# Rebalancing the fast path: x splitting, input checks, pair batches and output tiles moved between engines and phases

A Trainium2 kernel in raw Bass, reviewed for correctness before it was run.

## The reference

~~~python
import numpy as np
import jax
import jax.numpy as jnp
def _softmax(x, axis=-1):
    return jax.nn.softmax(x, axis=axis)
def _gelu(x):
    return jax.nn.gelu(x, approximate=True)
def _silu(x):
    return jax.nn.silu(x)
def _sigmoid(x):
    return jax.nn.sigmoid(x)
def _layernorm(x, axis=-1, eps=1e-05):
    m = jnp.mean(x, axis=axis, keepdims=True)
    v = jnp.var(x, axis=axis, keepdims=True)
    return (x - m) / jnp.sqrt(v + eps)
def _scatter_add(tgt, idx, src, axis=0):
    return tgt.at[idx].add(src)
def _segment_sum(src, seg, n):
    return jax.ops.segment_sum(src, seg, n)
kernel_name = 'mk_adj_resnorm_d2_adj_r2_8957dd'
def setup_inputs(seed: int=0):
    np.random.seed(seed)
    _w = jnp.asarray
    def _rec_inputs():
        import jax
        import jax.numpy as jnp
        _gk = jax.random.key(seed)
        x = -0.0004776 + 1.001 * jax.random.normal(jax.random.fold_in(_gk, 1), (1354, 512), jnp.float32)
        _w = (1.0 + jnp.arange(1354, dtype=jnp.float32)) ** (-0.5)
        _w = _w / _w.mean()
        _pij = jnp.clip(0.0014771 * _w[:, None] * _w[None, :], 0.0, 1.0)
        _a = jax.random.uniform(jax.random.fold_in(_gk, 2), (1354, 1354)) < _pij
        _a = jnp.logical_or(_a, jnp.eye(1354, dtype=bool))
        _af = _a.astype(jnp.float32)
        adj = _af
        return (x, adj)
    x, adj = _rec_inputs()
    def _L0_gnn_setup():
        import jax, jax.numpy as jnp
        import numpy as np
        N, H, E, HEADS = (1500, 512, 10000, 8)
        DK = H // HEADS
        key = jax.random.key(seed)
        k1, k2, k3, k4 = jax.random.split(key, 4)
        inst_feature = jax.random.normal(k1, (N, H), dtype=jnp.float32)
        rel_pair_index = jax.random.randint(k2, (E, 2), 0, N, dtype=jnp.int64)
        agg = jnp.zeros((N, N), dtype=jnp.float32)
        agg = agg.at[rel_pair_index[:, 0], rel_pair_index[:, 1]].set(1.0)
        agg = agg.at[jnp.arange(N), jnp.arange(N)].set(1.0)
        std = float(np.sqrt(2.0 / (H + DK)))
        Wq = jax.random.normal(k3, (H, H), dtype=jnp.float32) * std
        Wk = jax.random.normal(k4, (H, H), dtype=jnp.float32) * std
        bq = jnp.zeros((H,), dtype=jnp.float32)
        bk = jnp.zeros((H,), dtype=jnp.float32)
        return {'inst_feature': inst_feature, 'aggregator_matrix': agg, 'rel_pair_index': rel_pair_index, 'Wq': Wq, 'bq': bq, 'Wk': Wk, 'bk': bk}
    _L0_gnn_all = _L0_gnn_setup()
    _L0_gnn_in = {k: v for k, v in _L0_gnn_all.items() if k in ('rel_pair_index', 'Wq', 'bq', 'Wk', 'bk')}
    del _L0_gnn_all
    def _L1_gnn_setup():
        import jax, jax.numpy as jnp
        import numpy as np
        N = 4096
        D_IN = 512
        D_OUT = 512
        key = jax.random.key(seed)
        k1, k2, k3, k4 = jax.random.split(key, 4)
        features = jax.random.normal(k1, (N, D_IN), dtype=jnp.float32)
        adj = jax.random.uniform(k2, (N, N), dtype=jnp.float32)
        W = jax.random.normal(k3, (D_OUT, D_IN), dtype=jnp.float32) * (1.0 / np.sqrt(D_IN))
        b = jax.random.normal(k4, (D_OUT,), dtype=jnp.float32) * 0.01
        return {'features': features, 'adj': adj, 'W': W, 'b': b}
    _L1_gnn_all = _L1_gnn_setup()
    _L1_gnn_in = {k: v for k, v in _L1_gnn_all.items() if k in ('W', 'b')}
    del _L1_gnn_all
    return {'x': x, 'adj': adj, 'L0_gnn_rel_pair_index': _L0_gnn_in['rel_pair_index'], 'L0_gnn_Wq': _L0_gnn_in['Wq'], 'L0_gnn_bq': _L0_gnn_in['bq'], 'L0_gnn_Wk': _L0_gnn_in['Wk'], 'L0_gnn_bk': _L0_gnn_in['bk'], 'L1_gnn_W': _L1_gnn_in['W'], 'L1_gnn_b': _L1_gnn_in['b']}
def reference(x, adj, L0_gnn_rel_pair_index, L0_gnn_Wq, L0_gnn_bq, L0_gnn_Wk, L0_gnn_bk, L1_gnn_W, L1_gnn_b):
    import jax
    import jax.numpy as jnp
    def _L0_gnn_ref(inst_feature, aggregator_matrix, rel_pair_index, Wq, bq, Wk, bk):
        import jax, jax.numpy as jnp
        import numpy as np
        N, H, E, HEADS = (1500, 512, 10000, 8)
        DK = H // HEADS
        n = inst_feature.shape[0]
        sub = rel_pair_index[:, 0]
        obj = rel_pair_index[:, 1]
        q = (inst_feature[sub] @ Wq.T + bq).reshape(-1, HEADS, DK)
        k = (inst_feature[obj] @ Wk.T + bk).reshape(-1, HEADS, DK)
        att = ((q * k).sum(-1) / np.sqrt(DK)).T.astype(inst_feature.dtype)
        scores = jnp.zeros((HEADS, n, n), dtype=inst_feature.dtype)
        scores = scores.at[:, sub, obj].set(att)
        mask = (1.0 - aggregator_matrix).astype(bool)
        scores = jnp.where(mask[None], -jnp.inf, scores)
        di = jnp.arange(n)
        scores = scores.at[:, di, di].set(1e-07)
        attn = jax.nn.softmax(scores, axis=2)
        aggregator_factor = attn.sum(axis=0) / HEADS
        return aggregator_factor @ inst_feature
    def _L1_gnn_ref(features, adj, W, b):
        import jax, jax.numpy as jnp
        import numpy as np
        N = 4096
        D_IN = 512
        D_OUT = 512
        agg = adj @ features
        out = jnp.einsum('nd,od->no', agg, W) + b
        return jax.nn.relu(out)
    x = _layernorm(x + _L0_gnn_ref(x, adj, L0_gnn_rel_pair_index, L0_gnn_Wq, L0_gnn_bq, L0_gnn_Wk, L0_gnn_bk), axis=-1)
    x = _layernorm(x + _L1_gnn_ref(x, adj, L1_gnn_W, L1_gnn_b), axis=-1)
    return x
_drawn_inputs = setup_inputs
def setup_inputs(seed=0):
    import zlib
    import numpy as np
    out = dict(_drawn_inputs(seed))
    spreads = {'L0_gnn_bq': (0.0, 2.0), 'L0_gnn_bk': (0.0, 2.0)}
    factors = {'L0_gnn_Wq': 96.706, 'L0_gnn_Wk': 200.0, 'L1_gnn_b': 8.0}
    for name, (base, spread) in spreads.items():
        noise = np.random.default_rng([zlib.crc32(name.encode()), seed]).standard_normal(out[name].shape)
        drawn = base * np.exp(spread * noise) if base else spread * noise
        out[name] = jnp.asarray(drawn.astype(out[name].dtype))
    for name, factor in factors.items():
        out[name] = (out[name] * factor).astype(out[name].dtype)
    return out
~~~

## The kernel before

This version passed the check below.

Parts that the change does not touch are left out, as marked.

~~~python
import numpy as np
import concourse.bass as bass
from concourse import mybir
from contextlib import ExitStack
F32 = mybir.dt.float32
F16 = mybir.dt.float16
I32 = mybir.dt.int32
ALU = mybir.AluOpType
ACT = mybir.ActivationFunctionType
AX = mybir.AxisListType
N = 1354
D = 512
E = 10000
HEADS = 8
DK = D // HEADS
P = 128
DT = D // P
KT = -(-N // P)
KREM = N - (KT - 1) * P
EP, EC = 125, 80
assert EP * EC == E
EPS = 1e-5
DIAG = 1e-7
BIG = 3e38
GT = 11
GS = (N - P) // (GT - 1) + 1
GP = N - (GT - 1) * GS
assert GP <= P and GP >= GS
CHUNKS = [(c, min(512, N - c)) for c in range(0, N, 512)]
STAGES = 4
HALF = 64
SLOTS = HALF - 1
XS = 1024.0
AS = 32.0
WS = 256.0
YS = AS * WS
ALPHA = float(np.exp(np.float32(-DIAG)))
ALPHA1 = float(-np.expm1(-DIAG))
X_SQ_MAX = 3600.0
W_SQ_MAX = 5e4
DEG_MAX = 90.0
V_SQ_MAX = 3e9
BATCHES = [(0, 70), (70, EC)]
WARM = 13
CATCH_UP = 6
PREFIX_AT = 8
AT = [2, 5, 9, 20, 23, 26, 40, 48]
ZB = 4
ZDEG, ZMEAN, ZVAR, ZROOT = range(D, D + 4)
ZW = D + 4
C32 = 4 * P + 1
C16 = N + P + EP + HALF + P
G1 = 6
def krows(k):
    return P if k < KT - 1 else KREM
class Steps:
    def __init__(self, sem):
        self.sem, self.base, self.n = sem, 0, 0
    def did(self, ins):
        self.n += 1
        ins.then_inc(self.sem, 1)
    def wait(self, eng):
        eng.wait_ge(self.sem, self.base + self.n)
def general_path(nc, flag, flag_ready, x, xT, adj, adjT, pairs, wqT, bq, wkT, bk, wT, b, x2d, out):
    ctx = ExitStack()
    with ctx:
        def sb(name, shape, dt=F32):
            return ctx.enter_context(nc.sbuf_tensor("g_" + name, shape, dt))
        def sem(name):
            return ctx.enter_context(nc.semaphore("g_" + name))
# ... lines 71 to 78 left out
        ones_row = sb("ones_row", [1, P])
        pair_i = sb("pair_i", [EP, 2 * EC], I32)
        pair_f = sb("pair_f", [EP, 2, EC])
        neg = sb("neg", [EP, 2, EC])
        one_sub = sb("one_sub", [EP, EC, GP], F16)
        one_obj = sb("one_obj", [EP, 2, N], F16)
        zero16 = sb("zero16", [EP, GP], F16)
# ... lines 86 to 106 left out
        psum = ctx.enter_context(nc.psum_tensor("g_psum", [P, 8, 512], F32))
# ... lines 108 to 151 left out
        LOADS = 10
# ... lines 153 to 229 left out
        def _(pe):
            def body():
# ... lines 232 to 244 left out
                with pe.Fori(0, GT) as i:
# ... lines 246 to 256 left out
                    with pe.Fori(0, EC // 2) as c2:
                        for u in range(2):
                            pe.wait_ge(obj_ready, i * EC + c2 * 2 + (u + 1))
                            for c, w in CHUNKS:
                                last = nc.tensor.matmul(even[0:GP, c:c + w], one_sub[:, bass.ds(c2 * 2 + u, 1), :].rearrange("p o n -> p (o n)"),
# ... lines 262 to 320 left out
        def _(act):
            def body():
# ... lines 323 to 330 left out
                with act.Fori(0, GT) as i:
# ... lines 332 to 338 left out
                    for h in range(HEADS):
                        act.wait_ge(s_ok, i * HEADS + (h + 1))
                        nc.scalar.activation(p_t[:, :], s_t[:, :], ACT.Exp, bias=sm[:, 0:1],
                                             accum_out=sm[:, 1:2]).then_inc(p_ok, 1)
                    act.wait_ge(fT_ps, i + 1)
                    for g in range(3):
# ... lines 345 to 370 left out
        def _(dve):
            def body():
                step = Steps(chain)
                def link(ins):
                    step.did(ins)
                    step.wait(dve)
                dve.wait_ge(loaded, 16 * LOADS)
                dve.wait_ge(consts, 6)
# ... lines 379 to 384 left out
                for n, (free, count) in enumerate(starts):
                    nc.vector.memset(token[:, n:n + 1], 0.0).then_inc(free, count)
                before = step.n
                with dve.Fori(0, GT) as i:
                    step.base, step.n = i * PER1, before
                    nc.vector.tensor_tensor(one_sub[:, :, :],
                                            pair_f[:, 0, :].unsqueeze(2).to_broadcast([EP, EC, GP]),
                                            iota16[0:EP, None, 0:GP].to_broadcast([EP, EC, GP]),
                                            ALU.is_equal).then_inc(sub_ready, 1)
                    with dve.Fori(0, EC // 2) as c2:
                        for u in range(2):
                            dve.wait_ge(obj_free, i * EC + c2 * 2 + (u + 1))
                            nc.vector.tensor_scalar(one_obj[:, u, :], iota16[0:EP, :],
                                                    pair_f[:, 1, bass.ds(c2 * 2 + u, 1)], None,
                                                    ALU.is_equal).then_inc(obj_ready, 1)
                    dve.wait_ge(tile_in, 32 * i + 32)
                    link(nc.vector.tensor_scalar(on_diag[:, :], col_row[:, :], 0.0, None, ALU.is_equal))
# ... lines 402 to 408 left out
                    step.did(nc.vector.tensor_scalar(edge[:, :], even[0:GP, :], 1.0, None, ALU.min))
                    step.wait(dve)
                    nc.vector.scalar_tensor_tensor(edge[:, :], on_diag[:, :], 0.5, edge[:, :],
                                                   ALU.is_lt, ALU.mult).then_inc(em_used, 1)
# ... lines 413 to 442 left out
                    nc.vector.tensor_scalar(y_t[:, :], z_t[:, :], mv[:, 0:1], sm[:, 6:7],
                                            ALU.subtract, ALU.mult).then_inc(y_ok, 1)
                    assert step.n - before == PER1, step.n - before
                step = Steps(chain2)
                with dve.Fori(0, GT) as i:
# ... lines 448 to 452 left out
                    step.did(nc.vector.bn_stats(st[:, :], z_t[:, :]))
                    step.wait(dve)
                    nc.vector.tensor_copy(sm[:, 7:8], st[:, 0:1])
                    step.did(nc.vector.bn_aggr(mv[:, :], st[:, :]))
                    step.wait(dve)
                    nc.vector.tensor_scalar(sm[:, 4:5], mv[:, 1:2], EPS, None, ALU.add).then_inc(var2_ok, 1)
                    dve.wait_ge(std2_ok, i + 1)
                    step.did(nc.vector.reciprocal(sm[:, 6:7], sm[:, 5:6]))
                    step.wait(dve)
                    dve.wait_ge(y2_out, 16 * i + 16)
                    nc.vector.tensor_scalar(y_t[:, :], z_t[:, :], mv[:, 0:1], sm[:, 6:7],
                                            ALU.subtract, ALU.mult).then_inc(y2_ok, 1)
                    assert step.n == PER2, step.n
            v = flagged(dve)
# ... lines 467 to 473 left out
def fast_path(nc, flag, x, adj, adjT, diag, pairs, wqT, bq, wkT, bk, wT, b, const32, const16, zrows, out):
    ctx = ExitStack()
    with ctx:
        def sb(name, shape, dt=F32):
            return ctx.enter_context(nc.sbuf_tensor("f_" + name, shape, dt))
        def sem(name):
            return ctx.enter_context(nc.semaphore("f_" + name))
# ... lines 481 to 571 left out
        psum = ctx.enter_context(nc.psum_tensor("f_psum", [P, 8, 512], F32))
# ... lines 573 to 699 left out
        DEG_BANK = 6
        A_BANK = [4, 5, 6, 7, 0, 1]
        BLOCKS = [(2 * r + d, c) for r in range(2) for c in range(3) for d in range(2)]
        Y_BANK = [A_BANK[i % 6] for i in range(KT)]
        R_BANK = [2 + i % 2 for i in range(KT)]
        block = ctx.enter_context(nc.Block())
        @block.sync
        def _(sp):
            sp.dma_start(pair_i[:, :], pairs.rearrange("(p c) t -> p (c t)", p=EP)).then_inc(pairs_in, 16)
            for k in range(KT):
                r = krows(k)
                sp.dma_start(x32[0:r, k, :], x[k * P:k * P + r, :]).then_inc(x_in[k], 16)
                if k >= STAGES:
                    sp.wait_ge(a16_ok, k - STAGES + 1)
                    sp.wait_ge(adj_checked, k - STAGES + 1)
                if k == 0:
                    sp.dma_start(adj32[0][:, 0:G1 * P], adjT[0:P, 0:G1 * P]).then_inc(adj_first_in, 16)
                    sp.dma_start(adj32[0][:, G1 * P:N], adjT[0:P, G1 * P:N]).then_inc(adj_in[0], 16)
                else:
                    sp.dma_start(adj32[k % STAGES][0:r, :], adjT[k * P:k * P + r, :]).then_inc(adj_in[k % STAGES], 16)
            sp.dma_start(w32, wT.rearrange("(t p) n -> p t n", p=P)).then_inc(w_in, 16)
            sp.dma_start(c32[:, :], const32).then_inc(const_in, 16)
            sp.dma_start(c16[:, :], const16).then_inc(const_in, 16)
            sp.wait_ge(bt_zero, 1)
            for s in (SLOTS, HALF + SLOTS):
# ... lines 725 to 733 left out
            sp.wait_ge(a16_ok, KT)
            sp.wait_ge(adj_checked, KT)
            sp.dma_start(wqk[:, 0, :, :], wqT.rearrange("(t p) n -> p t n", p=P)).then_inc(wqk_in, 16)
            sp.dma_start(wqk[:, 1, :, :], wkT.rearrange("(t p) n -> p t n", p=P)).then_inc(wqk_in, 16)
# ... lines 738 to 744 left out
        def _(pool):
            g = nc.gpsimd
            g.memset(bt[:, :], 0.0).then_inc(bt_zero, 1)
            pool.wait_ge(look_ok, 1)
            for n, (c0, c1) in enumerate(BATCHES):
                for c in range(c0, c1):
                    g.indirect_dma_start(looked[:, c:c + 1], None,
                                         adj.rearrange("a (b o) -> (a b) o", o=1),
                                         bass.IndirectOffsetOnAxis(look_i[:, c:c + 1], 0)).then_inc(looked_in[n], 16)
            pool.wait_ge(index_ok, 1)
            pool.wait_ge(slot_ps, 1)
# ... lines 756 to 762 left out
            rows(zs[:, :], zrows, 0, zs_in)
            rows(a_col, adjT, 0, acol_in)
            for i in range(KT):
                r = krows(i)
                pool.wait_ge(r_copied, i + 1)
                g.tensor_tensor(x2[0:r, i, :], x2[0:r, i, :], r_sb[0:r, i % 3, :], ALU.add).then_inc(x2_fixed, 1)
        @block.scalar
        def _(act):
            s = nc.scalar
            did = Steps(act_chain)
            def link(ins):
                did.did(ins)
                did.wait(act)
            act.wait_ge(act_start, 1)
            did.did(s.activation(sd[:, 0:1], half[:, :], ACT.Square))
            def high_x(k):
                if k < KT:
                    r = krows(k)
                    act.wait_ge(x_in[k], 16)
                    s.activation(x16[0:r, 0, k, :], x32[0:r, k, :], ACT.Identity, scale=XS).then_inc(x_hi, 1)
            high_x(0)
            act.wait_ge(adj_first_in, 16)
            s.activation(a16[:, 0, 0:G1 * P], adj32[0][:, 0:G1 * P], ACT.Identity).then_inc(a16_first, 1)
            act.wait_ge(small_ok, 1)
            high_x(1)
            high_x(2)
            def check_adj(k):
                r = krows(k)
                act.wait_ge(adj_in[k % STAGES], 16 * (k // STAGES + 1))
                if k:
                    act.wait_ge(adj_checked, k)
                link(s.activation(square[0:r, :], adj32[k % STAGES][0:r, :], ACT.Square, bias=half[0:r, :]))
                s.activation(square[0:r, :], square[0:r, :], ACT.Square, bias=quarter[0:r, :],
                             accum_out=adj_off[0:r, k:k + 1]).then_inc(adj_checked, 1)
            for k in range(KT - STAGES):
                check_adj(k)
                high_x(k + 3)
            high_x(KT - 1)
            act.wait_ge(w_in, 16)
            s.activation(w16[:, 0, :, :], w32, ACT.Identity, scale=WS).then_inc(w_hi, 1)
            act.wait_ge(coef_ok, 2)
            def share(i):
                r = krows(i)
                if i >= 2:
                    act.wait_ge(z_ok, i - 1)
                s.activation(tx[0:r, i % 2, :], x32[0:r, i, :], ACT.Identity, scale=gb[0:r, i:i + 1]).then_inc(tx_ok, 1)
            def root(i):
                r = krows(i)
                act.wait_ge(var_ok, i + 1)
                s.activation(sd[0:r, i % 4:i % 4 + 1], z[0:r, i % ZB, ZVAR:ZVAR + 1], ACT.Sqrt, bias=eps26[0:r, :],
                             scale=1.0 / YS ** 2).then_inc(sd_ok, 1)
            def high(i):
                r = krows(i)
                act.wait_ge(x2_ok, i + 1)
                s.activation(x216[0:r, 0, i, :], x2[0:r, i, :], ACT.Identity, scale=XS / YS).then_inc(x2_hi, 1)
            share(0)
            for i in range(KT):
                if i + 1 < KT:
                    share(i + 1)
                root(i)
                if i >= 1:
                    high(i - 1)
            high(KT - 1)
            for k in range(KT - STAGES, KT):
                check_adj(k)
            act.wait_ge(adj_checked, KT)
            for k in range(KT):
                r = krows(k)
                link(s.activation(square[0:r, 0:D], x32[0:r, k, :], ACT.Square, accum_out=x_sq[0:r, k:k + 1]))
            act.wait_ge(small_in, 48)
            link(s.activation(square[0:2, 0:N // 2], diag_sb[:, :], ACT.Square, bias=one1[0:2, :],
                              accum_out=seen[0:2, 6:7]))
            s.activation(square[:, :].bitcast(F16)[:, 0:DT * D], w16[:, 0, :, :].rearrange("p t n -> p (t n)"),
                         ACT.Square, accum_out=seen[:, 2:3]).then_inc(checks, 1)
            def agg_high(n):
                t, c = BLOCKS[n]
                c0, w = CHUNKS[c]
                act.wait_ge(agg_ps, n + 1)
                if n == 0:
                    did.wait(act)
                s.activation(agg16[:, 0, t, c0:c0 + w], psum[:, A_BANK[n % 6], 0:w], ACT.Identity,
                             scale=AS / XS).then_inc(agg_hi, 1)
            def edge_xT():
                act.wait_ge(xsoT_ps, 1)
                s.activation(xsoT[:, :, :], psum[:, 3, :].rearrange("p (t n) -> p t n", n=HALF),
                             ACT.Identity).then_inc(xsoT_ok, 1)
            def edge_k():
                act.wait_ge(qk_ps, 1)
                for t in range(DT):
                    last = s.activation(kb[:, t, :], psum[:, 2, 256 + t * HALF:256 + (t + 1) * HALF], ACT.Identity,
                                        bias=bqk[:, 1, t:t + 1])
                last.then_inc(kb_ok, 1)
# ... lines 855 to 857 left out
            def edge_share():
                act.wait_ge(coefe_ok, 1)
                s.activation(txe[:, :], xs[:, :], ACT.Identity, scale=sm[:, 3:4]).then_inc(txe_ok, 1)
            def edge_root():
                act.wait_ge(ze_ok, 1)
                s.activation(sde[:, :], mve[:, 1:2], ACT.Sqrt, bias=eps1[:, :],
                             scale=1.0 / XS ** 2).then_inc(sde_ok, 1)
            def edge_dT():
                act.wait_ge(dT_ps, 1)
                s.activation(dT16[:, 0, :, :], psum[:, 2, :].rearrange("p (t n) -> p t n", n=P),
                             ACT.Identity).then_inc(dT_hi, 1)
            def edge_v():
                act.wait_ge(v_ok, 1)
                s.activation(square[:, 0:D], vv[:, :], ACT.Square, accum_out=seen[:, 5:6]).then_inc(vsq_ok, 1)
            def root2(i):
                r = krows(i)
                act.wait_ge(var2_ok, i + 1)
                s.activation(sd[0:r, i % 4:i % 4 + 1], z[0:r, i % ZB, ZVAR:ZVAR + 1], ACT.Sqrt,
                             bias=epsy[0:r, :]).then_inc(sd2_ok, 1)
            def copy_r(i):
                r = krows(i)
                act.wait_ge(r_ps, i + 1)
                if i >= 3:
                    act.wait_ge(x2_fixed, i - 2)
                s.activation(r_sb[0:r, i % 3, :], psum[0:r, R_BANK[i], :], ACT.Identity).then_inc(r_copied, 1)
            def normal(i):
                r = krows(i)
# ... lines 885 to 913 left out
        def _(dve):
            v = nc.vector
            did = Steps(chain)
            def link(ins):
                did.did(ins)
                did.wait(dve)
            v.memset(half[:, :], -0.5).then_inc(act_start, 1)
            v.memset(ones1[:, :], 1.0).then_inc(ones_ok, 1)
            v.memset(warm, 0.0).then_inc(warm_ok, 1)
            for t, value in ((quarter, -0.25), (one1, -1.0), (eps26, EPS * (XS / YS) ** 2),
                             (eps1, EPS), (epsy, EPS * YS ** 2), (adj_off, 0.0), (x_sq, 0.0), (seen, 0.0),
                             (deg, 0.0)):
                did.did(v.memset(t[:, :], value))
            for n, top in enumerate((0.0, X_SQ_MAX, W_SQ_MAX * WS ** 2, DEG_MAX, float(SLOTS), V_SQ_MAX, 0.0)):
                did.did(v.memset(limit[:, n:n + 1], top))
            did.did(v.memset(zero_e[:, :], 0.0))
            v.memset(vals[:, :, 2:3], 1.0).then_inc(small_ok, 1)
            def low_x(k):
                r = krows(k)
                dve.wait_ge(x_hi, k + 1)
                v.scalar_tensor_tensor(x16[0:r, 1, k, :], x32[0:r, k, :], XS, x16[0:r, 0, k, :],
                                       ALU.mult, ALU.subtract).then_inc(x_lo, 1)
            dve.wait_ge(pairs_in, 16)
            link(v.tensor_copy(pair_f[:, :, :], pair_i[:, :].rearrange("p (c t) -> p t c", t=2)))
            link(v.tensor_scalar(tmp_e[:, :, :], pair_f[:, :, :], 0.0, float(N), ALU.is_lt, ALU.mult))
            link(v.tensor_tensor(pair_f[:, :, :], pair_f[:, :, :], tmp_e[:, :, :], ALU.add))
            link(v.tensor_scalar(tmp_e[:, :, :], pair_f[:, :, :], 0.0, None, ALU.is_ge))
            low_x(0)
            link(v.scalar_tensor_tensor(tmp_e[:, :, :], pair_f[:, :, :], float(N), tmp_e[:, :, :], ALU.is_lt, ALU.mult))
            link(v.tensor_tensor(valid[:, :], pair_f[:, 0, :], pair_f[:, 1, :], ALU.not_equal))
            link(v.tensor_tensor(valid[:, :], valid[:, :], tmp_e[:, 0, :], ALU.mult))
            link(v.tensor_tensor(valid[:, :], valid[:, :], tmp_e[:, 1, :], ALU.mult))
            link(v.tensor_tensor(pair_f[:, :, :], pair_f[:, :, :], valid[:, None, :].to_broadcast([EP, 2, EC]), ALU.mult))
            link(v.scalar_tensor_tensor(look_f[:, :], pair_f[:, 0, :], float(N), pair_f[:, 1, :], ALU.mult, ALU.add))
            v.tensor_copy(look_i[:, :], look_f[:, :]).then_inc(look_ok, 1)
            did.did(v.tensor_copy(vals[:, :, 0:2].rearrange("p c t -> p t c"), pair_f[:, :, :]))
            for k in range(KT):
                r = krows(k)
                dve.wait_ge(adj_in[k % STAGES], 16 * (k // STAGES + 1))
                c0 = G1 * P if k == 0 else 0
                v.tensor_copy(a16[0:r, k, c0:N], adj32[k % STAGES][0:r, c0:N]).then_inc(a16_ok, 1)
                if k:
                    low_x(k)
# ... lines 957 to 964 left out
            for rows, cols in ((P, slice(0, KT - 1)), (KREM, slice(KT - 1, KT))):
# ... lines 966 to 969 left out
                did.did(v.tensor_scalar(cb[0:rows, cols], rzb[0:rows, cols], ALPHA, None, ALU.mult))
                v.tensor_scalar(gb[0:rows, cols], rzb[0:rows, cols], XS * ALPHA1, XS,
                                ALU.mult, ALU.add).then_inc(coef_ok, 1)
            def statistics(rows, i, ready, mark):
                dve.wait_ge(*mark)
                did.did(v.bn_stats(st[0:rows, i % 4, :], z[0:rows, i % ZB, 0:D]))
                did.wait(dve)
                v.bn_aggr(z[0:rows, i % ZB, ZMEAN:ZVAR + 1], st[0:rows, i % 4, :]).then_inc(ready, 1)
            def finish(i):
                r = krows(i)
                dve.wait_ge(sd_ok, i + 1)
                v.reciprocal(z[0:r, i % ZB, ZROOT:ZROOT + 1], sd[0:r, i % 4:i % 4 + 1]).then_inc(zrow_ok, 1)
                dve.wait_ge(zrow_ok, i + 1)
                v.tensor_scalar(x2[0:r, i, :], z[0:r, i % ZB, 0:D], z[0:r, i % ZB, ZMEAN:ZMEAN + 1],
                                z[0:r, i % ZB, ZROOT:ZROOT + 1], ALU.subtract, ALU.mult).then_inc(x2_ok, 1)
            def low(i):
                r = krows(i)
                dve.wait_ge(x2_hi, i + 1)
                v.scalar_tensor_tensor(x216[0:r, 1, i, :], x2[0:r, i, :], XS / YS, x216[0:r, 0, i, :],
                                       ALU.mult, ALU.subtract).then_inc(x2_lo, 1)
            dve.wait_ge(coef_ok, 2)
            for i in range(KT):
                r = krows(i)
                dve.wait_ge(l0_ps, i + 1)
                dve.wait_ge(tx_ok, i + 1)
                if i >= ZB:
                    dve.wait_ge(zrow_out[i % ZB], 16 * (i // ZB))
                did.did(v.tensor_copy(z[0:r, i % ZB, ZDEG:ZDEG + 1], deg[0:r, i:i + 1]))
                v.scalar_tensor_tensor(z[0:r, i % ZB, 0:D], psum[0:r, L0_BANK[i], :], cb[0:r, i:i + 1], tx[0:r, i % 2, :],
                                       ALU.mult, ALU.add).then_inc(z_ok, 1)
                statistics(r, i, var_ok, (z_ok, i + 1))
                if i >= 1:
                    finish(i - 1)
                if i >= 2:
                    low(i - 2)
            finish(KT - 1)
            low(KT - 2)
            low(KT - 1)
            dve.wait_ge(w_hi, 1)
            v.scalar_tensor_tensor(w16[:, 1, :, :].rearrange("p t n -> p (t n)"), w32.rearrange("p t n -> p (t n)"), WS,
                                   w16[:, 0, :, :].rearrange("p t n -> p (t n)"), ALU.mult, ALU.subtract).then_inc(w_lo, 1)
            dve.wait_ge(bt_in, 32)
            link(v.tensor_scalar(bt[:, :], bt[:, :], WS, None, ALU.mult))
            def agg_low(n):
                t, c = BLOCKS[n]
                c0, w = CHUNKS[c]
                dve.wait_ge(agg_hi, n + 1)
                v.scalar_tensor_tensor(agg16[:, 1, t, c0:c0 + w], psum[:, A_BANK[n % 6], 0:w], AS / XS,
                                       agg16[:, 0, t, c0:c0 + w], ALU.mult, ALU.subtract).then_inc(agg_lo, 1)
            dve.wait_ge(const_in, 32)
            did.did(v.memset(before[:, :], 0.0))
            def count(n):
                c0, c1 = BATCHES[n]
                dve.wait_ge(looked_in[n], 16 * (c1 - c0))
                link(v.scalar_tensor_tensor(active[:, c0:c1], looked[:, c0:c1], 1.0, valid[:, c0:c1], ALU.is_equal, ALU.mult))
                link(v.tensor_tensor_scan(upto[:, c0:c1], active[:, c0:c1], zero_e[:, c0:c1], before[0:EP, 0:1],
                                          ALU.add, ALU.add))
                v.tensor_tensor(total16[:, :], upto[:, c1 - 1:c1], before[0:EP, :], ALU.subtract).then_inc(total_ok, 1)
            def number(n):
                c0, c1 = BATCHES[n]
                w = c1 - c0
                dve.wait_ge(off_ps, n + 1)
                did.did(v.tensor_tensor(before[:, :], before[:, :], psum[:, 2, 1:2], ALU.add))
                link(v.scalar_tensor_tensor(pos[:, c0:c1], upto[:, c0:c1], psum[0:EP, 2, 0:1], active[:, c0:c1],
                                            ALU.add, ALU.mult))
                link(v.tensor_scalar(pos16[:, c0:c1], pos[:, c0:c1], 100.0, None, ALU.min))
                v.tensor_tensor(one_slot[:, c0:c1, :], pos16[:, c0:c1].unsqueeze(2).to_broadcast([EP, w, HALF]),
                                cap[:, None, :].to_broadcast([EP, w, HALF]), ALU.is_equal).then_inc(one_ok, 1)
            count(0)
            number(0)
            agg_low(0)
            agg_low(1)
            count(1)
            agg_low(2)
            number(1)
            agg_low(3)
            agg_low(4)
            agg_low(5)
            dve.wait_ge(slot_ps, 1)
            link(v.tensor_copy(slot16[:, :], psum[0:HALF, 3, 0:3]))
            v.tensor_tensor(spread[:, :, :], slot16[:, :].unsqueeze(2).to_broadcast([HALF, 3, P]),
                            twice16[:, None, :].to_broadcast([HALF, 3, P]), ALU.mult).then_inc(slot_ok, 1)
            dve.wait_ge(across_ps, 1)
            link(v.tensor_copy(slot[:, :], psum[:, 2, 384:387]))
            v.tensor_copy(slot_i[:, :], slot[:, 0:2]).then_inc(index_ok, 1)
            link(v.tensor_copy(across[:, :, :], psum[:, 2, 0:384].rearrange("p (t s) -> p t s", s=P)))
            v.scalar_tensor_tensor(rowm[:, :], across[:, 0, :], slot[:, 0:1], across[:, 2, :],
                                   ALU.is_equal, ALU.mult).then_inc(rowm_ok, 1)
            dve.wait_ge(rowm_ok, 1)
            link(v.scalar_tensor_tensor(pairm[:, :], across[:, 1, 0:HALF], slot[:, 1:2], rowm[:, 0:HALF],
                                        ALU.is_equal, ALU.mult))
            agg_low(6)
            did.did(v.tensor_scalar(rowoff[:, :], rowm[:, 0:HALF], -1.0, BIG, ALU.add, ALU.mult))
# ... lines 1063 to 1069 left out
            link(v.tensor_scalar(used32[:, :], slot[:, 2:3], AS, None, ALU.mult))
            v.tensor_scalar(oh16, iota16, slot[:, 0:1], YS / XS, ALU.is_equal, ALU.mult).then_inc(oh_ok, 1)
            dve.wait_ge(zs_in, 16)
            link(v.tensor_scalar(sm[:, 4:5], zs[:, ZDEG:ZDEG + 1], ALPHA, ALPHA1, ALU.mult, ALU.add))
# ... lines 1074 to 1111 left out
            link(v.tensor_scalar(cdw[:, :], cdw[:, :], 1.0 / HEADS, None, ALU.mult))
            link(v.scalar_tensor_tensor(sm[:, 0:1], cdw[:, 0:1], ul[:, 0:1], cdw[:, 2:3], ALU.mult, ALU.subtract))
            v.tensor_scalar(xoc, xo[0:HALF, :], sm[0:HALF, 0:1], -1.0, ALU.mult, ALU.mult).then_inc(xoc_ok, 1)
            did.did(v.tensor_tensor(sm[:, 1:2], cdw[:, 1:2], cdw[:, 0:1], ALU.subtract))
            link(v.tensor_scalar(sm[:, 2:3], cdw[:, 0:1], sm[:, 4:5], 1.0 / ALPHA, ALU.mult, ALU.mult))
            did.did(v.tensor_scalar(sm[:, 1:2], sm[:, 1:2], XS, XS, ALU.mult, ALU.add))
            link(v.tensor_tensor(sm[:, 3:4], sm[:, 2:3], sm[:, 6:7], ALU.mult))
            v.tensor_tensor(sm[:, 3:4], sm[:, 1:2], sm[:, 3:4], ALU.subtract).then_inc(coefe_ok, 1)
            dve.wait_ge(txe_ok, 1)
            link(v.scalar_tensor_tensor(ze[:, 0, :], zs[:, 0:D], sm[:, 2:3], txe, ALU.mult, ALU.add))
            dve.wait_ge(corr_ps, 1)
            link(v.scalar_tensor_tensor(ze[:, 0, :], psum[:, 3, :], XS, ze[:, 0, :], ALU.mult, ALU.add))
            link(v.bn_stats(ste[:, :], ze[:, 0, :]))
            v.bn_aggr(mve[:, :], ste[:, :]).then_inc(ze_ok, 1)
            dve.wait_ge(sde_ok, 1)
            link(v.reciprocal(rse[:, :], sde[:, :]))
            link(v.tensor_scalar(rse[:, :], rse[:, :], ul[:, 1:2], None, ALU.mult))
            link(v.tensor_scalar(ze[:, 0, :], ze[:, 0, :], mve[:, 0:1], rse[:, 0:1], ALU.subtract, ALU.mult))
            v.tensor_tensor(delta, ze[:, 0, :], ze[:, 1, :], ALU.subtract).then_inc(delta_ok, 1)
            dve.wait_ge(delta_ok, 1)
            did.did(v.tensor_copy(d16[0:HALF, :], delta[0:HALF, :]))
            link(v.tensor_copy(hi_tmp[HALF:P, 0, :], delta[HALF:P, :]))
            v.tensor_tensor(d16[HALF:P, :], delta[HALF:P, :], hi_tmp[HALF:P, 0, :], ALU.subtract).then_inc(d16_ok, 1)
            agg_low(9)
            agg_low(10)
            agg_low(11)
            dve.wait_ge(dT_hi, 1)
            v.tensor_tensor(dT16[:, 1, :, :].rearrange("p t n -> p (t n)"), psum[:, 2, :],
                            dT16[:, 0, :, :].rearrange("p t n -> p (t n)"), ALU.subtract).then_inc(dT_lo, 1)
            dve.wait_ge(dw_ps, 1)
            v.scalar_tensor_tensor(vv[:, :], psum[:, 3, :], 1.0 / XS, bt[:, :], ALU.mult, ALU.add).then_inc(v_ok, 1)
            dve.wait_ge(v_ok, 1)
            did.did(v.tensor_copy(v16[0:HALF, :], vv[0:HALF, :]))
            link(v.tensor_copy(hi_tmp[HALF:P, 1, :], vv[HALF:P, :]))
            v.tensor_tensor(v16[HALF:P, :], vv[HALF:P, :], hi_tmp[HALF:P, 1, :], ALU.subtract).then_inc(v16_ok, 1)
            def limits():
                dve.wait_ge(checks, 1)
                dve.wait_ge(vsq_ok, 1)
                did.did(v.tensor_copy(seen[:, 4:5], before[:, :]))
                did.did(v.tensor_reduce(seen[:, 0:1], adj_off[:, :], AX.X, ALU.add))
                did.did(v.tensor_reduce(seen[:, 1:2], x_sq[:, :], AX.X, ALU.max))
                link(v.tensor_reduce(seen[:, 3:4], deg[:, :], AX.X, ALU.max))
                link(v.tensor_tensor(kept[:, :], seen[:, :], limit[:, :], ALU.is_le))
                link(v.tensor_reduce(kept1[:, :], kept[:, :], AX.X, ALU.min))
                v.tensor_copy(kept16[:, :], kept1[:, :]).then_inc(kept_ok, 1)
            def flag_out():
                dve.wait_ge(kept_ps, 1)
                v.tensor_scalar(flag[0:1, 0:1], psum[0:1, 3, 0:1], P - 0.5, None, ALU.is_lt).then_inc(flag_ok, 1)
                dve.wait_ge(flag_ok, 1)
            def finish2(i):
                r = krows(i)
                dve.wait_ge(sd2_ok, i + 1)
                link(v.reciprocal(rs[0:r, i % 4:i % 4 + 1], sd[0:r, i % 4:i % 4 + 1]))
                v.tensor_scalar(nb[0:r, i % 4:i % 4 + 1], z[0:r, i % ZB, ZMEAN:ZMEAN + 1], rs[0:r, i % 4:i % 4 + 1], -1.0,
                                ALU.mult, ALU.mult).then_inc(bias_ok, 1)
            for i in range(KT):
                r = krows(i)
                dve.wait_ge(y_ps, i + 1)
                dve.wait_ge(x2_fixed, i + 1)
# ... lines 1171 to 1183 left out
        def _(pe):
# ... lines 1185 to 1224 left out
            def prefix(n):
                pe.wait_ge(total_ok, n + 1)
                if n:
                    pe.wait_ge(one_ok, n)
                else:
                    pe.wait_ge(const_in, 32)
                mm(psum[0:EP, 2, 0:1], tri, total16[:, :], start=True, stop=True)
                mm(psum[:, 2, 1:2], ones16[0:EP, :], total16[:, :], start=True, stop=True).then_inc(off_ps, 1)
            def fill_slots(n):
                pe.wait_ge(one_ok, n + 1)
# ... lines 1235 to 1251 left out
            STEPS = [(n, k) for n in range(G1, 2 * G1) for k in range(KT)]
# ... lines 1253 to 1300 left out
            blocks(a[7], len(STEPS))
            def out_tile(i):
                if i < KT:
                    m = krows(i)
# ... lines 1305 to 1310 left out
                    for t in range(DT):
                        for h, hw in ((0, 0), (0, 1), (1, 0)):
                            mm(psum[0:m, Y_BANK[i], :], agg16[:, h, t, i * P:i * P + m], w16[:, hw, t, :],
                               start=(t == 0 and (h, hw) == (0, 0)), stop=False)
            def difference(i):
                if i < KT:
                    m = krows(i)
                    if i >= 2:
                        pe.wait_ge(r_copied, i - 1)
# ... lines 1320 to 1325 left out
            pe.wait_ge(w_lo, 1)
            out_tile(0)
            transpose_delta()
            out_tile(1)
            pe.wait_ge(dT_lo, 1)
            for t in range(DT):
                for h, hw in ((0, 0), (0, 1), (1, 0)):
                    last = mm(psum[:, 3, :], dT16[:, h, t, :], w16[:, hw, t, :],
                              start=(t == 0 and (h, hw) == (0, 0)), stop=(t == DT - 1 and h == 1))
            last.then_inc(dw_ps, 1)
            pe.wait_ge(d16_ok, 1)
            pe.wait_ge(oh_ok, 1)
            difference(0)
            out_tile(2)
            pe.wait_ge(v_ok, 1)
            difference(1)
            pe.wait_ge(v16_ok, 1)
            pe.wait_ge(ac_ok, 1)
            for i in range(KT):
                m = krows(i)
                mm(psum[0:m, Y_BANK[i], :], ac16[:, i * P:i * P + m], v16[:, :], start=False, stop=True).then_inc(y_ps, 1)
                difference(i + 2)
                out_tile(i + 3)
                if i == KT - 3:
                    pe.wait_ge(kept_ok, 1)
                    pe.wait_ge(r_copied, KT - 1)
                    mm(psum[:, 3, 0:1], ones16, kept16[:, :], start=True, stop=True).then_inc(kept_ps, 1)
def shape_constants():
    row, column = np.arange(P)[:, None], np.arange(P)[None, :]
    c32 = np.zeros((P, C32), np.float32)
    c32[:, 0:P] = row == column
    c32[:, P:P + HALF] = row % HALF == column[:, 0:HALF]
    c32[:, P + HALF:2 * P] = row % HALF > column[:, 0:HALF]
    for a in range(2):
        c32[a * HALF:(a + 1) * HALF, (2 + a) * P:(3 + a) * P] = DK ** -0.5
    c32[:, 4 * P] = AS * (np.arange(P) % HALF == SLOTS)
    c16 = np.zeros((P, C16), np.float16)
    c16[:, 0:N] = np.arange(N)
# ... lines 1364 to 1368 left out
def build(nc, x, adj, pairs, bq, bk, b, diag, xT, adjT, wqT, wkT, wT, const32, const16, x2d, zrows, out):
    with ExitStack() as ctx:
        flag = ctx.enter_context(nc.sbuf_tensor("flag", [1, 1], I32))
        fast_path(nc, flag, x, adj, adjT, diag, pairs, wqT, bq, wkT, bk, wT, b, const32, const16, zrows, out)
        general_path(nc, flag, None, x, xT, adj, adjT, pairs, wqT, bq, wkT, bk, wT, b, x2d, out)
def kernel(**inputs):
# ... lines 1375 to 1388 left out
    for name, a in given.items():
        a = _np.ascontiguousarray(a)
        arrays["in_" + name] = a
        aps[name] = nc.dram_tensor("in_" + name, a.shape, _mybir.dt.from_np(a.dtype), kind="ExternalInput").ap()
    out = nc.dram_tensor("out", (N, D), F32, kind="ExternalOutput").ap()
    x2d = nc.dram_tensor("x2d", (N, D), F32, kind="Internal").ap()
    zrows = nc.dram_tensor("zrows", (N, ZW), F32, kind="Internal").ap()
# ... lines 1396 to 1399 left out
~~~

## The change

The change moves work off the critical stretches of the fast path. The high halves of x tiles 1 to 10 are now made on the Vector engine beside the low halves. The Scalar engine's bound checks on W and x move into places where it would otherwise sit idle, ahead of and inside the first layer's loop. The first batch of looked-up pairs shrinks to 62 columns and is counted before the W low half, and the tensor engine spaces its output tiles with `CLOSE_UP`.

~~~diff
--- before.py
+++ after.py
@@ -39,12 +39,13 @@
 X_SQ_MAX = 3600.0
 W_SQ_MAX = 5e4
 DEG_MAX = 90.0
 V_SQ_MAX = 3e9
-BATCHES = [(0, 70), (70, EC)]
+BATCHES = [(0, 62), (62, EC)]
 WARM = 13
 CATCH_UP = 6
-PREFIX_AT = 8
+CLOSE_UP = (3, 5)
+PREFIX_AT = 7
 AT = [2, 5, 9, 20, 23, 26, 40, 48]
 ZB = 4
 ZDEG, ZMEAN, ZVAR, ZROOT = range(D, D + 4)
 ZW = D + 4
@@ -774,19 +775,13 @@
                 did.did(ins)
                 did.wait(act)
             act.wait_ge(act_start, 1)
             did.did(s.activation(sd[:, 0:1], half[:, :], ACT.Square))
-            def high_x(k):
-                if k < KT:
-                    r = krows(k)
-                    act.wait_ge(x_in[k], 16)
-                    s.activation(x16[0:r, 0, k, :], x32[0:r, k, :], ACT.Identity, scale=XS).then_inc(x_hi, 1)
-            high_x(0)
+            act.wait_ge(x_in[0], 16)
+            s.activation(x16[:, 0, 0, :], x32[:, 0, :], ACT.Identity, scale=XS).then_inc(x_hi, 1)
             act.wait_ge(adj_first_in, 16)
             s.activation(a16[:, 0, 0:G1 * P], adj32[0][:, 0:G1 * P], ACT.Identity).then_inc(a16_first, 1)
             act.wait_ge(small_ok, 1)
-            high_x(1)
-            high_x(2)
             def check_adj(k):
                 r = krows(k)
                 act.wait_ge(adj_in[k % STAGES], 16 * (k // STAGES + 1))
                 if k:
@@ -795,12 +790,15 @@
                 s.activation(square[0:r, :], square[0:r, :], ACT.Square, bias=quarter[0:r, :],
                              accum_out=adj_off[0:r, k:k + 1]).then_inc(adj_checked, 1)
             for k in range(KT - STAGES):
                 check_adj(k)
-                high_x(k + 3)
-            high_x(KT - 1)
             act.wait_ge(w_in, 16)
             s.activation(w16[:, 0, :, :], w32, ACT.Identity, scale=WS).then_inc(w_hi, 1)
+            did.wait(act)
+            act.wait_ge(adj_checked, KT - STAGES)
+            s.activation(square[:, :].bitcast(F16)[:, 0:DT * D], w16[:, 0, :, :].rearrange("p t n -> p (t n)"),
+                         ACT.Square, accum_out=seen[:, 2:3]).then_inc(checks, 1)
+            act.wait_ge(checks, 1)
             act.wait_ge(coef_ok, 2)
             def share(i):
                 r = krows(i)
                 if i >= 2:
@@ -821,20 +819,17 @@
                     share(i + 1)
                 root(i)
                 if i >= 1:
                     high(i - 1)
+                r = krows(i)
+                link(s.activation(square[0:r, 0:D], x32[0:r, i, :], ACT.Square, accum_out=x_sq[0:r, i:i + 1]))
             high(KT - 1)
             for k in range(KT - STAGES, KT):
                 check_adj(k)
             act.wait_ge(adj_checked, KT)
-            for k in range(KT):
-                r = krows(k)
-                link(s.activation(square[0:r, 0:D], x32[0:r, k, :], ACT.Square, accum_out=x_sq[0:r, k:k + 1]))
             act.wait_ge(small_in, 48)
             link(s.activation(square[0:2, 0:N // 2], diag_sb[:, :], ACT.Square, bias=one1[0:2, :],
                               accum_out=seen[0:2, 6:7]))
-            s.activation(square[:, :].bitcast(F16)[:, 0:DT * D], w16[:, 0, :, :].rearrange("p t n -> p (t n)"),
-                         ACT.Square, accum_out=seen[:, 2:3]).then_inc(checks, 1)
             def agg_high(n):
                 t, c = BLOCKS[n]
                 c0, w = CHUNKS[c]
                 act.wait_ge(agg_ps, n + 1)
@@ -929,8 +924,11 @@
             did.did(v.memset(zero_e[:, :], 0.0))
             v.memset(vals[:, :, 2:3], 1.0).then_inc(small_ok, 1)
             def low_x(k):
                 r = krows(k)
+                if k:
+                    dve.wait_ge(x_in[k], 16)
+                    v.tensor_scalar(x16[0:r, 0, k, :], x32[0:r, k, :], XS, None, ALU.mult).then_inc(x_hi, 1)
                 dve.wait_ge(x_hi, k + 1)
                 v.scalar_tensor_tensor(x16[0:r, 1, k, :], x32[0:r, k, :], XS, x16[0:r, 0, k, :],
                                        ALU.mult, ALU.subtract).then_inc(x_lo, 1)
             dve.wait_ge(pairs_in, 16)
@@ -986,8 +984,15 @@
                 r = krows(i)
                 dve.wait_ge(x2_hi, i + 1)
                 v.scalar_tensor_tensor(x216[0:r, 1, i, :], x2[0:r, i, :], XS / YS, x216[0:r, 0, i, :],
                                        ALU.mult, ALU.subtract).then_inc(x2_lo, 1)
+            def count(n):
+                c0, c1 = BATCHES[n]
+                dve.wait_ge(looked_in[n], 16 * (c1 - c0))
+                link(v.scalar_tensor_tensor(active[:, c0:c1], looked[:, c0:c1], 1.0, valid[:, c0:c1], ALU.is_equal, ALU.mult))
+                link(v.tensor_tensor_scan(upto[:, c0:c1], active[:, c0:c1], zero_e[:, c0:c1], before[0:EP, 0:1],
+                                          ALU.add, ALU.add))
+                v.tensor_tensor(total16[:, :], upto[:, c1 - 1:c1], before[0:EP, :], ALU.subtract).then_inc(total_ok, 1)
             dve.wait_ge(coef_ok, 2)
             for i in range(KT):
                 r = krows(i)
                 dve.wait_ge(l0_ps, i + 1)
@@ -1004,8 +1009,11 @@
                     low(i - 2)
             finish(KT - 1)
             low(KT - 2)
             low(KT - 1)
+            dve.wait_ge(const_in, 32)
+            did.did(v.memset(before[:, :], 0.0))
+            count(0)
             dve.wait_ge(w_hi, 1)
             v.scalar_tensor_tensor(w16[:, 1, :, :].rearrange("p t n -> p (t n)"), w32.rearrange("p t n -> p (t n)"), WS,
                                    w16[:, 0, :, :].rearrange("p t n -> p (t n)"), ALU.mult, ALU.subtract).then_inc(w_lo, 1)
             dve.wait_ge(bt_in, 32)
@@ -1015,17 +1023,8 @@
                 c0, w = CHUNKS[c]
                 dve.wait_ge(agg_hi, n + 1)
                 v.scalar_tensor_tensor(agg16[:, 1, t, c0:c0 + w], psum[:, A_BANK[n % 6], 0:w], AS / XS,
                                        agg16[:, 0, t, c0:c0 + w], ALU.mult, ALU.subtract).then_inc(agg_lo, 1)
-            dve.wait_ge(const_in, 32)
-            did.did(v.memset(before[:, :], 0.0))
-            def count(n):
-                c0, c1 = BATCHES[n]
-                dve.wait_ge(looked_in[n], 16 * (c1 - c0))
-                link(v.scalar_tensor_tensor(active[:, c0:c1], looked[:, c0:c1], 1.0, valid[:, c0:c1], ALU.is_equal, ALU.mult))
-                link(v.tensor_tensor_scan(upto[:, c0:c1], active[:, c0:c1], zero_e[:, c0:c1], before[0:EP, 0:1],
-                                          ALU.add, ALU.add))
-                v.tensor_tensor(total16[:, :], upto[:, c1 - 1:c1], before[0:EP, :], ALU.subtract).then_inc(total_ok, 1)
             def number(n):
                 c0, c1 = BATCHES[n]
                 w = c1 - c0
                 dve.wait_ge(off_ps, n + 1)
@@ -1034,9 +1033,8 @@
                                             ALU.add, ALU.mult))
                 link(v.tensor_scalar(pos16[:, c0:c1], pos[:, c0:c1], 100.0, None, ALU.min))
                 v.tensor_tensor(one_slot[:, c0:c1, :], pos16[:, c0:c1].unsqueeze(2).to_broadcast([EP, w, HALF]),
                                 cap[:, None, :].to_broadcast([EP, w, HALF]), ALU.is_equal).then_inc(one_ok, 1)
-            count(0)
             number(0)
             agg_low(0)
             agg_low(1)
             count(1)
@@ -1145,8 +1143,9 @@
             link(v.tensor_copy(hi_tmp[HALF:P, 1, :], vv[HALF:P, :]))
             v.tensor_tensor(v16[HALF:P, :], vv[HALF:P, :], hi_tmp[HALF:P, 1, :], ALU.subtract).then_inc(v16_ok, 1)
             def limits():
                 dve.wait_ge(checks, 1)
+                dve.wait_ge(adj_checked, KT)
                 dve.wait_ge(vsq_ok, 1)
                 did.did(v.tensor_copy(seen[:, 4:5], before[:, :]))
                 did.did(v.tensor_reduce(seen[:, 0:1], adj_off[:, :], AX.X, ALU.add))
                 did.did(v.tensor_reduce(seen[:, 1:2], x_sq[:, :], AX.X, ALU.max))
@@ -1340,13 +1339,16 @@
             pe.wait_ge(v_ok, 1)
             difference(1)
             pe.wait_ge(v16_ok, 1)
             pe.wait_ge(ac_ok, 1)
+            tile = 3
             for i in range(KT):
                 m = krows(i)
                 mm(psum[0:m, Y_BANK[i], :], ac16[:, i * P:i * P + m], v16[:, :], start=False, stop=True).then_inc(y_ps, 1)
                 difference(i + 2)
-                out_tile(i + 3)
+                if i not in CLOSE_UP:
+                    out_tile(tile)
+                    tile += 1
                 if i == KT - 3:
                     pe.wait_ge(kept_ok, 1)
                     pe.wait_ge(r_copied, KT - 1)
                     mm(psum[:, 3, 0:1], ones16, kept16[:, :], start=True, stop=True).then_inc(kept_ps, 1)
~~~

## The check

The check is the build for the chip, then a run in the instruction-level simulator with its race detector on. The run must end, and the outputs must be finite and agree with the reference within bounds. The ways it can end:

A. it passes
B. a data race: two accesses to the same memory (SBUF, PSUM or DRAM) that nothing orders, a PSUM bank conflict among them
C. a semaphore race: a wait that different increments can meet, or an increment or clear that is not ordered with a wait and can change what the wait sees
D. deadlock or hang: instructions wait on each other for ever, whether the build finds the cycle, the simulator stops, or the run times out
E. NaN or inf turns up in an output or on the way
F. wrong values: finite, but they differ from the reference by more than the check allows
G. a read of memory that was never written or still holds another tile's data, or an access out of bounds
H. the build refuses the kernel: no space, an operand or instruction that the hardware rules do not allow, or a check of the builder such as low-precision accumulation
I. the chip stops the program with an error

## The review, before the run

**W check on the Scalar engine (least trusted).** The new order is `s.activation(w16[:, 0, :, :], w32, ...).then_inc(w_hi, 1)`, then `did.wait(act)`, then `act.wait_ge(adj_checked, KT - STAGES)`, then a Square that reads `w16[:, 0, :, :]`.
- The producer increments only `w_hi`, so `did.n` does not count it. At this point `did.n` is 1 (the `sd` square) plus 7 (one link per `check_adj(0..6)`), which is 8.
- The link inside `check_adj(6)` already waited for 8, so `did.wait(act)` adds nothing.
- `adj_checked` reaches 7 from the second square of `check_adj(6)`, which also precedes the W write. That wait protects `square` but says nothing about `w16`.
- No Scalar wait on `w_hi` is shown. The read follows the write in the queue with no completion wait between them.

In the old order the Square came after many linked activations. A wait on a later compute instruction's increment covers earlier compute instructions on the same engine, as `kb_ok` on the last of four writes assumes. Moving the Square up removed that cover.

Program order on one engine is not treated as enough in this kernel. `check_adj` links its first square before the in-place second. `finish` waits on its own `zrow_ok`, `rowm_ok` and `v_ok` get self-waits, and the new `low_x` waits on the `x_hi` it has just raised. The Trainium skill's "VectorE: DVE Perf Modes" also reports stale same-engine reads without a semaphore, including a ScalarE case. A race detector should report read-after-write on `w16`.

**`square` reuse.** `act.wait_ge(checks, 1)` follows the W Square, each x square is linked, and `check_adj(7)` waits for `adj_checked` 7. Safe. The view needs 2048 fp16, or 1024 fp32 words, the same view as before.

**`x_hi` with two writers.** The Scalar engine gives increment 1. The Vector engine waits for 1 in `low_x(0)` before its own increment in `low_x(1)`, then waits for k+1 each time. The values are chained, with a total of 11. Safe.

**`x32` on the Scalar engine without `x_in[1..10]`.** `share` and the x squares run after `coef_ok` 2. The Vector engine raises that after `low_x(1..10)`, each of which waited for `x_in[k]`. Ordered transitively.

**`limits`.** `checks` now fires early. `adj_checked` 11 covers `adj_off` and the earlier linked `x_sq` writes. `vsq_ok` comes from `edge_v`, later in the Scalar queue, so it covers `seen[0:2, 6:7]` too. Safe.

**Loads and deadlock.** The load for k = 10 needs `a16_ok` 7 and `adj_checked` 7. The Scalar engine supplies the latter before it waits for `w_in`, and the Vector copies need their DMAs, the x loads, and `x_hi` 1 and `a16_first`, which the Scalar engine raises before `check_adj(0)`. No cycle found.

**Pair batches.** There are 62 and 18 indirect DMAs, with waits of 992 and 288. `count(0)` follows `const_in` and the memset of `before`, whose completion the first link covers. `total16` is rewritten only after `number(0)` waited for `off_ps`. `prefix(0)` writes bank 2 after `total_ok`, which follows all the first layer's Vector PSUM reads. The placement by `PREFIX_AT` is not visible.

**Output tiles.** After tiles 0 to 2, iterations 0, 1, 2, 4, 6, 7, 8, 9 issue tiles 3 to 10. Tile 6 comes at i=4 and tile 7 at i=6, each before its final matmul. Tile 11 is refused by `if i < KT`. Each bank's former tile, six earlier, has already been closed. No deadlock found; the bank-free wait is elided.

**Numerics and build.** The fp16 high half is the same product on another engine, and the low half subtracts the stored value. Shapes and dtypes are ordinary. `seen` is zeroed before `small_ok`.

Chances: A 13%, B 77%, C 3%, D 3%, E 0.5%, F 1%, G 1%, H 1%, I 0.5%.

Forecast: B.

## The result

The version failed with a data race.

~~~text
RaceCondition: Single-core race (core 0)
READ(f_w16) without proper synchronization with prior op WRITE(f_w16) which is Activation instruction #18, but this READ is only synchronized with Activation instructions through #17.
Prior Instruction I-478 : ACT Activation wait:S[f_w_in]>=16 out=[dt.float16@f_w16_set:[[4096, 128], [1, 2048]]] in=[dt.float32@f_shared_set:[[2560, 128], [1, 2048]], 0, 256, 0] func=ActivationFunctionType.Identity  update:S[f_w_hi]++1
Current Instruction I-481 : ACT Activation wait:S[f_adj_checked]>=7 out=[dt.float16@f_square_set:[[2708, 128], [1, 2048]], dt.float32@f_seen_set+2:[[7, 128], [1, 1]]] in=[dt.float16@f_w16_set:[[4096, 128], [1, 2048]], 0, 1, 0] func=ActivationFunctionType.Square  update:S[f_checks]++1
~~~

## The repair

A later version passed the same check. Against the failing version:

~~~diff
--- before.py
+++ after.py
@@ -787,19 +787,19 @@
                 if k:
                     act.wait_ge(adj_checked, k)
                 link(s.activation(square[0:r, :], adj32[k % STAGES][0:r, :], ACT.Square, bias=half[0:r, :]))
                 s.activation(square[0:r, :], square[0:r, :], ACT.Square, bias=quarter[0:r, :],
                              accum_out=adj_off[0:r, k:k + 1]).then_inc(adj_checked, 1)
             for k in range(KT - STAGES):
                 check_adj(k)
             act.wait_ge(w_in, 16)
             s.activation(w16[:, 0, :, :], w32, ACT.Identity, scale=WS).then_inc(w_hi, 1)
-            did.wait(act)
+            act.wait_ge(w_hi, 1)
             act.wait_ge(adj_checked, KT - STAGES)
             s.activation(square[:, :].bitcast(F16)[:, 0:DT * D], w16[:, 0, :, :].rearrange("p t n -> p (t n)"),
                          ACT.Square, accum_out=seen[:, 2:3]).then_inc(checks, 1)
             act.wait_ge(checks, 1)
             act.wait_ge(coef_ok, 2)
             def share(i):
                 r = krows(i)
                 if i >= 2:
                     act.wait_ge(z_ok, i - 1)
~~~

## Why

The fault is on the Scalar engine, in the W check that the change moved up. The new order is:

- `s.activation(w16[:, 0, :, :], w32, ACT.Identity, scale=WS).then_inc(w_hi, 1)` writes `w16`.
- `did.wait(act)` and `act.wait_ge(adj_checked, KT - STAGES)` follow.
- The next activation squares `w16[:, 0, :, :]` into `seen[:, 2:3]`.

The read needs a wait that cannot be met before the write has completed, and neither wait is one. The write increments only `w_hi`. `did` counts what goes through `did.did` or `link`, which here is one `sd` square plus the first square of each `check_adj(0)` to `check_adj(6)`, so 8. `link` in `check_adj(6)` had already waited for 8. `adj_checked` reaches 7 (`KT - STAGES`, 11 - 4) at the second square of `check_adj(6)`, which also stands before the W write.

The tool's numbers agree with a count of the activations in code order from 1. The `sd` square is #1, the high half of x tile 0 is #2 and the `a16_first` copy is #3. The seven `check_adj` calls of two activations each are #4 to #17, and the W write is #18. The second square of `check_adj(6)` is therefore #17, the one that brings `adj_checked` to 7. The message says the read is synchronised "only synchronized with Activation instructions through #17" and that the unsynchronised write is #18. Its operands match too: the write has `w_hi` as update, and the read has `f_checks` as update and `f_adj_checked` >= 7 as wait.

In the earlier version the same Square stood much later, after linked activations that follow the W write in the queue. Each `link` there increments `act_chain` and waits for it, so the write was covered without a wait of its own. The move took that cover away.

The repair replaces `did.wait(act)` with `act.wait_ge(w_hi, 1)`. The lines shown raise `w_hi` only at the W write, and the increment is attached to that instruction, so the value 1 means that it has completed. This is a real ordering and cures the race rather than silencing the check. Dropping `did.wait(act)` loses nothing, since its count had already been met.

The repair diff touches no other line, and the repaired version passed. The other parts of the change therefore have nothing to do with this failure: the Vector engine's high halves of x, the x squares inside the loop, the new `act.wait_ge(checks, 1)`, the 62-column batch, the earlier `count(0)`, `PREFIX_AT`, the extra wait in `limits` and `CLOSE_UP`. `act.wait_ge(adj_checked, KT - STAGES)` was in both versions. It concerns the reuse of `square`, not `w16`. Whether it is still needed beside the `w_hi` wait is not settled (not run).

## On a chip

It could do harm: the sum of squares of W in `seen[:, 2:3]`, which `limits` compares with its bound, could include stale `w16` values and so mislead the check. The Trainium skill's "VectorE: DVE Perf Modes" reports stale same-engine reads on trn2 when no semaphore stands between, for a VectorE statistic used as a scalar operand, the tail of a VectorE tile, and a ScalarE accumulator output used as the next op's `scale`. This exact ScalarE tile-to-tile case is not among those measurements, and no chip run is shown.

## The review in hindsight

The review named the fault and the letter. The deciding step was to ask what each of the two waits counts. It worked out that `did.n` was 8 and already met in `check_adj(6)`, and that `adj_checked` 7 comes from "the second square of `check_adj(6)`, which also precedes the W write". The tool's #17 and #18 are that same pair.

It also explained why the old place was safe ("In the old order the Square came after many linked activations"). That turned a moved block into a lost ordering rather than a harmless reshuffle. The places it closed, such as the `x_hi` chain, the reuse of `square` and the tile order under `CLOSE_UP`, are consistent with the repaired version, which passed with all of them unchanged.

## What to carry to other kernels

When a consumer is moved closer to its producer on the same engine, look for the completion wait that used to stand between them and confirm that one still does. Check a wait by which instruction's increment brings it to its value: a chain counter such as `Steps` does not count an instruction that increments a different semaphore, so a wait on a count reached before that instruction does not cover it. Waiting on the producer's own semaphore, as `act.wait_ge(w_hi, 1)` does here, gives the ordering directly, provided that no other increment can bring the semaphore to that value.
